# Per-batch conditional GELU MLP with residual connection and layer normalization

A Trainium2 kernel in raw Bass, and a series of changes to it. Each change is traced through the code, then its result is given.

The kernel runs 16 batches of 512 tokens, and every engine but sync reads the batch's condition from `cond_sb` and branches to the NR, TSR, SR or NONE path. Weights, inputs and activations are held as fp32r high and low parts, and `product` sums three matmuls per operand pair into the eight PSUM banks. Scalar makes the high parts of the inputs and the GELU; vector makes their low parts, the residual sum, the statistics and the centring; gpsimd splits most weights, adds the last bias, computes `rstd` and adds beta; sync moves most of the data. Counting semaphores order everything: `take` waits for a count and subtracts it, while semaphores such as `s_split` only grow. The last batch has its own tail, in which vector finishes the fourth tile itself.

## The reference

~~~python
import numpy as np
import jax
import jax.numpy as jnp
def _softmax(x, axis=-1):
    return jax.nn.softmax(x, axis=axis)
def _gelu(x):
    return jax.nn.gelu(x, approximate=True)
def _silu(x):
    return jax.nn.silu(x)
def _sigmoid(x):
    return jax.nn.sigmoid(x)
def _layernorm(x, axis=-1, eps=1e-05):
    m = jnp.mean(x, axis=axis, keepdims=True)
    v = jnp.var(x, axis=axis, keepdims=True)
    return (x - m) / jnp.sqrt(v + eps)
def _scatter_add(tgt, idx, src, axis=0):
    return tgt.at[idx].add(src)
def _segment_sum(src, seg, n):
    return jax.ops.segment_sum(src, seg, n)
kernel_name = 'mk_cond_seq_d1_seqx_r2_a484a7'
def setup_inputs(seed: int=0):
    np.random.seed(seed)
    _w = jnp.asarray
    def _rec_inputs():
        import jax
        import jax.numpy as jnp
        _rk = jax.random.key(seed)
        x = -7.109e-05 + 0.9999 * jax.random.normal(jax.random.fold_in(_rk, 1), (16, 512, 512), jnp.float32)
        _lenS = 512 - jax.random.randint(jax.random.fold_in(_rk, 7), (16,), 0, max(1, 512 // 4) + 1, jnp.int32)
        _lenS2 = 512 - jax.random.randint(jax.random.fold_in(_rk, 8), (16,), 0, max(1, 512 // 4) + 1, jnp.int32)
        itok_B_0_2 = jax.random.randint(jax.random.fold_in(_rk, 11), (16,), 0, 3, jnp.int32)
        return (x, itok_B_0_2)
    x, itok_B_0_2 = _rec_inputs()
    def _L0_cond_setup():
        import jax, jax.numpy as jnp
        import numpy as np
        H = 512
        EPS = 1e-05
        def _gelu(x):
            return jax.nn.gelu(x, approximate=False)
        key = jax.random.key(seed)
        ks = jax.random.split(key, 16)
        s = 1.0 / np.sqrt(H)
        inp = {'x': jax.random.normal(ks[0], (64, 512, H), dtype=jnp.float32), 'condition': jax.random.randint(ks[1], (64,), 0, 3), 'w1_nr': jax.random.normal(ks[2], (H, H), dtype=jnp.float32) * s, 'b1_nr': jnp.zeros((H,), dtype=jnp.float32), 'w2_nr': jax.random.normal(ks[3], (H, H), dtype=jnp.float32) * s, 'b2_nr': jnp.zeros((H,), dtype=jnp.float32), 'w1_tsr': jax.random.normal(ks[4], (H, H), dtype=jnp.float32) * s, 'b1_tsr': jnp.zeros((H,), dtype=jnp.float32), 'w2_tsr': jax.random.normal(ks[5], (H, H), dtype=jnp.float32) * s, 'b2_tsr': jnp.zeros((H,), dtype=jnp.float32), 'w1_sr': jax.random.normal(ks[6], (H, 2 * H), dtype=jnp.float32) * s, 'b1_sr': jnp.zeros((2 * H,), dtype=jnp.float32), 'w2_sr': jax.random.normal(ks[7], (2 * H, H), dtype=jnp.float32) * (1.0 / np.sqrt(2 * H)), 'b2_sr': jnp.zeros((H,), dtype=jnp.float32), 'w3_sr': jax.random.normal(ks[8], (H, H), dtype=jnp.float32) * s, 'b3_sr': jnp.zeros((H,), dtype=jnp.float32), 'gamma': jnp.ones((H,), dtype=jnp.float32), 'beta': jnp.zeros((H,), dtype=jnp.float32)}
        return inp
    _L0_cond_all = _L0_cond_setup()
    _L0_cond_in = {k: v for k, v in _L0_cond_all.items() if k in ('w1_nr', 'b1_nr', 'w2_nr', 'b2_nr', 'w1_tsr', 'b1_tsr', 'w2_tsr', 'b2_tsr', 'w1_sr', 'b1_sr', 'w2_sr', 'b2_sr', 'w3_sr', 'b3_sr', 'gamma', 'beta')}
    del _L0_cond_all
    return {'x': x, 'itok_B_0_2': itok_B_0_2, 'L0_cond_w1_nr': _L0_cond_in['w1_nr'], 'L0_cond_b1_nr': _L0_cond_in['b1_nr'], 'L0_cond_w2_nr': _L0_cond_in['w2_nr'], 'L0_cond_b2_nr': _L0_cond_in['b2_nr'], 'L0_cond_w1_tsr': _L0_cond_in['w1_tsr'], 'L0_cond_b1_tsr': _L0_cond_in['b1_tsr'], 'L0_cond_w2_tsr': _L0_cond_in['w2_tsr'], 'L0_cond_b2_tsr': _L0_cond_in['b2_tsr'], 'L0_cond_w1_sr': _L0_cond_in['w1_sr'], 'L0_cond_b1_sr': _L0_cond_in['b1_sr'], 'L0_cond_w2_sr': _L0_cond_in['w2_sr'], 'L0_cond_b2_sr': _L0_cond_in['b2_sr'], 'L0_cond_w3_sr': _L0_cond_in['w3_sr'], 'L0_cond_b3_sr': _L0_cond_in['b3_sr'], 'L0_cond_gamma': _L0_cond_in['gamma'], 'L0_cond_beta': _L0_cond_in['beta']}
def reference(x, itok_B_0_2, L0_cond_w1_nr, L0_cond_b1_nr, L0_cond_w2_nr, L0_cond_b2_nr, L0_cond_w1_tsr, L0_cond_b1_tsr, L0_cond_w2_tsr, L0_cond_b2_tsr, L0_cond_w1_sr, L0_cond_b1_sr, L0_cond_w2_sr, L0_cond_b2_sr, L0_cond_w3_sr, L0_cond_b3_sr, L0_cond_gamma, L0_cond_beta):
    import jax
    import jax.numpy as jnp
    def _L0_cond_ref(x, condition, w1_nr, b1_nr, w2_nr, b2_nr, w1_tsr, b1_tsr, w2_tsr, b2_tsr, w1_sr, b1_sr, w2_sr, b2_sr, w3_sr, b3_sr, gamma, beta):
        import jax, jax.numpy as jnp
        import numpy as np
        H = 512
        EPS = 1e-05
        def _gelu(x):
            return jax.nn.gelu(x, approximate=False)
        out_nr = _gelu(jnp.einsum('bth,hk->btk', x, w1_nr) + b1_nr)
        out_nr = jnp.einsum('bth,hk->btk', out_nr, w2_nr) + b2_nr
        out_tsr = _gelu(jnp.einsum('bth,hk->btk', x, w1_tsr) + b1_tsr)
        out_tsr = jnp.einsum('bth,hk->btk', out_tsr, w2_tsr) + b2_tsr
        h = _gelu(jnp.einsum('bth,hk->btk', x, w1_sr) + b1_sr)
        h = _gelu(jnp.einsum('bth,hk->btk', h, w2_sr) + b2_sr)
        out_sr = jnp.einsum('bth,hk->btk', h, w3_sr) + b3_sr
        c = condition[:, None, None]
        out = jnp.where(c == 0, out_nr, jnp.where(c == 1, out_tsr, jnp.where(c == 2, out_sr, jnp.zeros_like(x))))
        y = x + out
        mu = jnp.mean(y, axis=-1, keepdims=True)
        var = jnp.mean((y - mu) ** 2, axis=-1, keepdims=True)
        return (y - mu) * jax.lax.rsqrt(var + EPS) * gamma + beta
    x = _L0_cond_ref(x, itok_B_0_2, L0_cond_w1_nr, L0_cond_b1_nr, L0_cond_w2_nr, L0_cond_b2_nr, L0_cond_w1_tsr, L0_cond_b1_tsr, L0_cond_w2_tsr, L0_cond_b2_tsr, L0_cond_w1_sr, L0_cond_b1_sr, L0_cond_w2_sr, L0_cond_b2_sr, L0_cond_w3_sr, L0_cond_b3_sr, L0_cond_gamma, L0_cond_beta)
    return x
_drawn_inputs = setup_inputs
def setup_inputs(seed=0):
    import zlib
    import numpy as np
    out = dict(_drawn_inputs(seed))
    spreads = {'L0_cond_b1_nr': (0.0, 0.1),
     'L0_cond_b2_nr': (0.0, 0.1),
     'L0_cond_b1_tsr': (0.0, 0.332),
     'L0_cond_b2_tsr': (0.0, 0.1),
     'L0_cond_b1_sr': (0.0, 0.319),
     'L0_cond_b2_sr': (0.0, 0.1),
     'L0_cond_b3_sr': (0.0, 0.1),
     'L0_cond_gamma': (1.0, 0.2),
     'L0_cond_beta': (0.0, 0.1)}
    factors = {}
    for name, (base, spread) in spreads.items():
        noise = np.random.default_rng([zlib.crc32(name.encode()), seed]).standard_normal(out[name].shape)
        drawn = base * np.exp(spread * noise) if base else spread * noise
        out[name] = jnp.asarray(drawn.astype(out[name].dtype))
    for name, factor in factors.items():
        out[name] = (out[name] * factor).astype(out[name].dtype)
    return out
~~~

## The kernel

This version passes the check below.

~~~python
from contextlib import ExitStack
import concourse.bass as bass
from concourse import mybir
P = 128
NBATCH = 16
T = 512
H = 512
HC = H // P
TT = T // P
EPS = 1e-5
NR, TSR, SR, NONE = 0, 1, 2, 3
W1, W2, W3 = {NR: 0, SR: 8, TSR: 28}, {NR: 4, SR: 16, TSR: 32}, {SR: 24}
N_WCHUNK = 36
PAIRS = {"nr": (0, 4), "sr1": (4, 4), "sr2": (8, 4), "sr3": (12, 2), "tsr": (14, 4)}
B1, B2 = {NR: 0, TSR: 4, SR: 8}, {SR: 16}
N_BCOL = 20
R_GAMMA, R_BETA, N_ROW = 3, 4, 5
POOL_FIRST = [("sr1", 0), ("sr1", 1)]
POOL_SR = [("sr2", 0), ("sr1", 2), ("sr1", 3), ("sr2", 1), ("sr2", 2), ("sr2", 3), ("sr3", 0), ("sr3", 1)]
POOL_TSR = [("tsr", n) for n in range(4)]
POOL_ALL = POOL_SR + POOL_TSR
ORDER = ([(0, 0), (0, 1), (1, 0), (1, 1), (2, 0), (3, 0), (2, 1), (3, 1)] +
         [(j, t) for t in (2, 3) for j in range(4)])
ORDER_SR = [(j, t) for j in range(2) for t in range(TT)] + [(j, t) for t in range(TT) for j in (2, 3)]
FINISHED_BY_OTHERS_END = 3
N_WARM, N_WARM_SHORT = 9, 14
def conditional_mlp(nc, x, x_t, cond, weights, bias_cols, rows, out):
    fp32, fp32r, i32 = mybir.dt.float32, mybir.dt.float32r, mybir.dt.int32
    ALU, ACT = mybir.AluOpType, mybir.ActivationFunctionType
    ctx = ExitStack()
    with ctx:
        def sb(name, shape, dt=fp32):
            return ctx.enter_context(nc.sbuf_tensor(name, shape, dt))
        def sem(name):
            return ctx.enter_context(nc.semaphore(name))
        w_place = (nc.sbuf_base + 31) // 32 * 32
        sb("w_slab", [P, N_WCHUNK, H])
        w_raw = nc.alloc_sbuf_tensor_at("w_raw", [P, N_WCHUNK, H], fp32, offset=w_place)
        w_lo = nc.alloc_sbuf_tensor_at("w_lo", [P, N_WCHUNK, H], fp32r, offset=w_place)
        w_hi = sb("w_hi", [P, N_WCHUNK, H], fp32r)
        stage = sb("stage", [P, 2, 2, T])
        x_hi = sb("x_hi", [P, HC, T], fp32r)
        x_lo = sb("x_lo", [P, HC, T], fp32r)
        g_hi = sb("g_hi", [P, 4, T], fp32r)
        g_lo = sb("g_lo", [P, 4, T], fp32r)
        y = sb("y", [P, TT, H])
        row = sb("row", [P, N_ROW, H])
        bcol = sb("bcol", [P, N_BCOL])
        cond_sb = sb("cond_sb", [1, NBATCH + 1], i32)
        bn = sb("bn", [P, TT, 6])
        mv = sb("mv", [P, TT, 2])
        var_eps = sb("var_eps", [P, TT])
        rstd = sb("rstd", [P, TT])
        power = sb("power", [P, TT])
        unused = sb("unused", [1, 1])
        bank = [ctx.enter_context(nc.psum_tensor(f"bank{i}", [P, 512], fp32)) for i in range(8)]
        g_hi32 = g_hi[:, :, :].bitcast(fp32)
        ones = nc.const_aps.tensor(1.0, [P, 512], mybir.dt.bfloat16)
        x_hi32 = x_hi[:, :, :].bitcast(fp32)
        w_hi32 = w_hi[:, :, :].bitcast(fp32)
        s_cond, s_pad = sem("s_cond"), sem("s_pad")
        s_const = sem("s_const")
        s_rows = sem("s_rows")
        s_power = sem("s_power")
        s_x_piece = [sem(f"s_x_piece{c}") for c in range(2)]
        s_w_piece = [sem(f"s_w_piece{c}") for c in range(2)]
        s_loaded = {(g, n): sem(f"s_loaded_{g}_{n}") for g, (_, count) in PAIRS.items()
                    for n in range(1 if g == "nr" else 0, count)}
        s_full = [sem(f"s_full{f}") for f in range(2)]
        s_stage = [sem(f"s_stage{f}") for f in range(2)]
        s_hi = sem("s_hi")
        s_first, s_first_w, s_nr = sem("s_first"), sem("s_first_w"), sem("s_nr")
        s_split = {g: sem(f"s_split_{g}") for g in ("sr1", "sr2", "sr3", "tsr")}
        s_x01, s_x23 = sem("s_x01"), sem("s_x23")
        s_h, s_g, s_gs = sem("s_h"), sem("s_g"), sem("s_gs")
        s_y, s_acc = sem("s_y"), sem("s_acc")
        s_row = [sem(f"s_x_row{t}") for t in range(TT)]
        s_xb, s_ev, s_bn, s_mv = sem("s_xb"), sem("s_ev"), sem("s_bn"), sem("s_mv")
        s_moments, s_var = sem("s_moments"), sem("s_var")
        s_own = sem("s_own")
        s_rstd, s_rstd_end = sem("s_rstd"), sem("s_rstd_end")
        s_v, s_v_end = sem("s_v"), sem("s_v_end")
        s_n = sem("s_n")
        s_fin, s_fin_end = sem("s_fin"), sem("s_fin_end")
        s_out = [sem(f"s_out{t}") for t in range(TT)]
        def take(eng, s, n=1):
            eng.wait_ge(s, n)
            eng.sem_inc(s, -n)
        def dispatch(eng, c, body):
            with eng.If_cmp(c, NR, "IS_EQ"):
                body(NR)
            with eng.Else():
                with eng.If_cmp(c, SR, "IS_EQ"):
                    body(SR)
                with eng.Else():
                    with eng.If_cmp(c, TSR, "IS_EQ"):
                        body(TSR)
                    with eng.Else():
                        body(NONE)
        def first_condition(eng):
            eng.wait_ge(s_cond, 16)
            eng.wait_ge(s_pad, 1)
            c = eng.alloc_register(f"condition_{eng.engine.name}")
            eng.reg_load(c, cond_sb[0:1, 0:1])
            return c
        def batch(eng, c, b, step):
            def read_next():
                nxt = cond_sb[0:1, b + 1:b + 2] if isinstance(b, int) else cond_sb[0:1, bass.ds(b + 1, 1)]
                eng.reg_load(c, nxt)
            dispatch(eng, c, lambda kind: step(kind, read_next))
        def n_hidden(kind):
            return {NR: 4, TSR: 4, SR: 8, NONE: 0}[kind]
        def hidden_bank(kind, j):
            if kind != SR:
                return j
            return (3, 2)[j] if j < 2 else 4 + (j - 2) % 4
        def pair(item):
            group, n = item
            first = 2 * (PAIRS[group][0] + n)
            return slice(first, first + 2)
        block = ctx.enter_context(nc.Block())
        @block.sync
        def _(eng):
            x_rows = x.rearrange("b (p c) h -> b p c h", c=TT)
            out_rows = out.rearrange("b (p c) h -> b p c h", c=TT)
            x_halves = x_t.rearrange("b f p n -> (b f) p n")
            def load_pair(item):
                group, n = item
                eng.dma_start(w_raw[:, pair(item), :], weights[PAIRS[group][0] + n].rearrange("p (c n) -> p c n", c=2)
                              ).then_inc(s_loaded[item], 16)
            def tile_of(dram, b, t):
                return dram[bass.ds(b, 1), :, t, :].rearrange("a p h -> p (a h)")
            def store(b, t, finished=s_fin):
                take(eng, finished)
                eng.dma_start(tile_of(out_rows, b, t), y[:, t, :]).then_inc(s_out[t], 16)
            def load_row(b, t):
                eng.dma_start(y[:, t, :], tile_of(x_rows, b, t)).then_inc(s_row[t], 16)
            def load_x(half, f):
                eng.dma_start(stage[:, f, :, :], half.rearrange("p (c n) -> p c n", c=2)).then_inc(s_full[f], 16)
            for c in range(2):
                n = slice(c * T, c * T + T)
                eng.dma_start(stage[:, 0, c, :], x_halves[0][:, n]).then_inc(s_x_piece[c], 16)
                eng.dma_start(w_raw[:, c, :], weights[0][:, n]).then_inc(s_w_piece[c], 16)
            load_x(x_halves[1], 1)
            load_pair(("nr", 1))
            eng.dma_start(bcol[:, :], bias_cols).then_inc(s_const, 16)
            for item in [("nr", 2), ("nr", 3)] + POOL_FIRST:
                load_pair(item)
            eng.dma_start(row[:, :, :].rearrange("p r h -> p (r h)"), rows.rearrange("r h -> (r h)").partition_broadcast(P)
                          ).then_inc(s_rows, 16)
            for f in range(2):
                take(eng, s_stage[f])
                load_x(x_halves[2 + f], f)
            for t in range(TT):
                load_row(0, t)
            landed = POOL_FIRST + POOL_ALL
            for item in POOL_ALL:
                eng.wait_ge(s_loaded[landed[landed.index(item) - 2]], 16)
                load_pair(item)
            def step(b, last=False):
                if not last:
                    for f in range(2):
                        take(eng, s_stage[f])
                        load_x(x_halves[bass.ds(b * 2 + (2 + f), 1), :, :].rearrange("a p n -> p (a n)"), f)
                def reload(t):
                    take(eng, s_out[t], 16)
                    load_row(b, t)
                for t in range(TT):
                    store(b - 1, t)
                    if t >= 2:
                        reload(t - 2)
                reload(2)
                reload(3)
            with eng.Fori(1, NBATCH - 1) as b:
                step(b)
            step(NBATCH - 1, True)
            for t in range(TT):
                store(NBATCH - 1, t, s_fin if t < FINISHED_BY_OTHERS_END else s_fin_end)
            for t in range(TT):
                take(eng, s_out[t], 16)
        @block.tensor
        def _(eng):
            def product(dst, a_hi, a_lo, b_hi, b_lo, first, final):
                eng.matmul(dst, a_hi, b_hi, start=first, stop=False)
                eng.matmul(dst, a_hi, b_lo, start=False, stop=False)
                return eng.matmul(dst, a_lo, b_hi, start=False, stop=final)
            def layer1(kind, j):
                dst, n = bank[hidden_bank(kind, j)][:, :], bass.ts(j % HC, P)
                for c in range(HC):
                    w = W1[kind] + HC * (j // HC) + c
                    sums = product(dst, w_hi[:, w, n], w_lo[:, w, n], x_hi[:, c, :], x_lo[:, c, :], c == 0, c == HC - 1)
                sums.then_inc(s_h, 1)
            def layer2_sr(j, i):
                w, n = W2[SR] + j, bass.ts(i, P)
                return product(bank[i][:, :], w_hi[:, w, n], w_lo[:, w, n], g_hi[:, j % 4, :], g_lo[:, j % 4, :], j == 0, j == 7)
            def last_layer(w, order, claim):
                seen = 0
                for j, t in order:
                    if j == seen:
                        take(eng, s_gs)
                        seen += 1
                    if claim and j == 0:
                        take(eng, s_acc)
                    n = bass.ts(t, P)
                    sums = product(bank[4 + t][:, :], g_hi[:, j, n], g_lo[:, j, n], w_hi[:, w + j, :], w_lo[:, w + j, :],
                                   j == 0, j == HC - 1)
                    if j == HC - 1:
                        sums.then_inc(s_y, 1)
            def x_taken(f):
                eng.sem_inc(s_stage[f], 1)
            def part(j, c, which):
                dst, n, w = bank[j][:, :], bass.ts(j, P), W1[NR] + c
                a, b = (w_lo if which == 2 else w_hi), (x_lo if which == 1 else x_hi)
                return eng.matmul(dst, a[:, w, n], b[:, c, :], start=c == 0 and which == 0, stop=c == HC - 1 and which == 2)
            def step(kind, read_next):
                if kind == NR:
                    take(eng, s_x01, 1)
                    for c in range(2):
                        eng.wait_ge(s_first, c + 1)
                        eng.wait_ge(s_first_w, c + 1)
                        for which in range(3):
                            if which == 1:
                                if c == 0:
                                    eng.wait_ge(s_nr, 1)
                                else:
                                    take(eng, s_x01, 1)
                                    x_taken(0)
                            if which == 2:
                                eng.wait_ge(s_nr, 2 + c)
                            for j in range(HC):
                                part(j, c, which)
                        if c == 0:
                            read_next()
                    take(eng, s_x23, 1)
                    for c in (2, 3):
                        if c == 3:
                            take(eng, s_x23, 1)
                            x_taken(1)
                        eng.wait_ge(s_first, 3 + c)
                        if c == 2:
                            eng.wait_ge(s_nr, 4)
                        for j in range(2):
                            part(j, c, 0)
                            part(j, c, 1)
                        eng.wait_ge(s_nr, 3 + c)
                        for j in range(2):
                            sums = part(j, c, 2)
                            if c == 3:
                                sums.then_inc(s_h, 1)
                    for j in (2, 3):
                        for c in (2, 3):
                            for which in range(3):
                                sums = part(j, c, which)
                        sums.then_inc(s_h, 1)
                    eng.wait_ge(s_nr, 8)
                    last_layer(W2[kind], ORDER, claim=True)
                    return
                take(eng, s_x01, 2)
                x_taken(0)
                take(eng, s_x23, 2)
                x_taken(1)
                if kind == NONE:
                    read_next()
                    return
                if kind == TSR:
                    eng.wait_ge(s_split["tsr"], 4)
                    for j in range(HC):
                        layer1(kind, j)
                        if j == 0:
                            read_next()
                    last_layer(W2[kind], ORDER, claim=True)
                    return
                eng.wait_ge(s_split["sr1"], 2)
                for j in range(4):
                    if j >= 2:
                        take(eng, s_acc)
                    layer1(kind, j)
                    if j == 0:
                        read_next()
                for first in (0, 2, 4):
                    eng.wait_ge(s_split["sr2"], first // 2 + 1)
                    for j in (first, first + 1):
                        if j != 1:
                            take(eng, s_gs)
                        for i in range(HC):
                            if j == 0 and i == 2:
                                take(eng, s_gs)
                            layer2_sr(j, i)
                    if first < 4:
                        for j in (first + 4, first + 5):
                            if j < 6:
                                take(eng, s_acc)
                            eng.wait_ge(s_split["sr1"], 4)
                            layer1(kind, j)
                eng.wait_ge(s_split["sr2"], 4)
                take(eng, s_gs, 2)
                for i in range(HC):
                    layer2_sr(6, i)
                    layer2_sr(7, i).then_inc(s_h, 1)
                eng.wait_ge(s_split["sr3"], 2)
                last_layer(W3[SR], ORDER_SR, claim=False)
            for _ in range(N_WARM):
                eng.matmul(bank[7][:, :], ones[:, 0:P], ones, start=True, stop=True)
            for _ in range(N_WARM_SHORT):
                eng.matmul(bank[7][:, 0:P], ones[:, 0:P], ones[:, 0:P], start=True, stop=True)
            eng.sem_inc(s_acc, 4)
            eng.sem_inc(s_x01, 1)
            eng.sem_inc(s_x23, 1)
            cond_of = first_condition(eng)
            def kinds(b):
                def read_next():
                    eng.reg_load(cond_of, cond_sb[0:1, bass.ds(b + 1, 1)])
                def body(kind):
                    with nc.body(f"tensor_kind_{kind}", valid_engines=[eng.engine]):
                        ahead = eng.mark_branch_hint_location()
                        step(kind, read_next)
                        eng.br("tensor_kinds_end").branch_hint(ahead)
                def test(kind, otherwise):
                    eng.br_cmp(cond_of, kind, on_true=f"tensor_kind_{kind}", on_false=otherwise, comp_op="IS_EQ")
                test(NR, "tensor_not_nr")
                body(NR)
                with nc.body("tensor_not_nr", valid_engines=[eng.engine]):
                    test(SR, "tensor_not_sr")
                body(SR)
                with nc.body("tensor_not_sr", valid_engines=[eng.engine]):
                    test(TSR, f"tensor_kind_{NONE}")
                body(TSR)
                body(NONE)
                nc.switch_bb("tensor_kinds_end")
            with eng.Fori(0, NBATCH) as b:
                kinds(b)
        @block.scalar
        def _(eng):
            def gelu(psum, slot, col, landed=1):
                if landed:
                    take(eng, s_h, landed)
                b = bcol[:, col:col + 1]
                eng.activation(g_hi[:, slot, :], psum, ACT.Gelu, bias=b)
                eng.activation(psum, psum, ACT.Gelu, bias=b).then_inc(s_g, 1)
            def split_x(f):
                take(eng, s_full[f], 16)
                eng.copy(x_hi[:, 2 * f:2 * f + 2, :], stage[:, f, :, :]).then_inc(s_hi, 1)
            def body(kind, read_next, last):
                read_next()
                for j in range(n_hidden(kind)):
                    gelu(bank[hidden_bank(kind, j)][:, :], j % 4, B1[kind] + j)
                if kind == SR:
                    for i in range(HC):
                        gelu(bank[i][:, :], i, B2[SR] + i, (1, 1, 2, 0)[i])
                if not last:
                    split_x(0)
                    split_x(1)
                for t in range(FINISHED_BY_OTHERS_END if last else TT):
                    take(eng, s_v)
                    if kind != NONE:
                        eng.sem_inc(s_acc, 1)
                    take(eng, s_rstd)
                    eng.activation(y[:, t, :], y[:, t, :], ACT.Copy, scale=rstd[:, t:t + 1]).then_inc(s_n, 1)
            eng.dma_start(cond_sb[:, 0:NBATCH], cond.rearrange("(a b) -> a b", a=1)).then_inc(s_cond, 16)
            eng.wait_ge(s_power, 1)
            eng.activation(unused[0:1, :], power[0:1, 0:1], ACT.Gelu)
            def hi(dst, src, landed):
                eng.wait_ge(landed, 16)
                eng.copy(dst, src).then_inc(s_first, 1)
            for c in range(2):
                hi(x_hi[:, c, :], stage[:, 0, c, :], s_x_piece[c])
            for c in (2, 3):
                hi(x_hi[:, c, :], stage[:, 1, c - 2, :], s_full[1])
            eng.sem_inc(s_full[1], -16)
            for c in (2, 3):
                hi(w_hi[:, c, :], w_raw[:, c, :], s_loaded["nr", 1])
            for n in (2, 3):
                hi(w_hi[:, pair(("nr", n)), :], w_raw[:, pair(("nr", n)), :], s_loaded["nr", n])
            eng.wait_ge(s_const, 16)
            cond_of = first_condition(eng)
            with eng.Fori(0, NBATCH - 1) as b:
                batch(eng, cond_of, b, lambda kind, read_next: body(kind, read_next, False))
            batch(eng, cond_of, NBATCH - 1, lambda kind, read_next: body(kind, read_next, True))
        @block.vector
        def _(eng):
            def lo_chunk(psum, slot):
                take(eng, s_g)
                eng.tensor_tensor(g_lo[:, slot, :], psum, g_hi32[:, slot, :], ALU.subtract).then_inc(s_gs, 1)
            def split_x(f, done, n):
                c = slice(2 * f, 2 * f + 2)
                take(eng, s_hi)
                eng.tensor_tensor(x_lo[:, c, :], stage[:, f, :, :], x_hi32[:, c, :], ALU.subtract).then_inc(done, n)
            def made_in(kind, t):
                return y[:, t, :] if kind == NONE else bank[4 + t][:, :]
            def residual(kind, t):
                take(eng, s_xb)
                if kind != NONE:
                    take(eng, s_y)
                    eng.tensor_tensor(bank[4 + t][:, :], bank[4 + t][:, :], y[:, t, :], ALU.add).then_inc(s_ev, 1)
            def stats(kind, t):
                if kind != NONE:
                    take(eng, s_ev)
                eng.bn_stats(bn[:, t, :], made_in(kind, t)).then_inc(s_bn, 1)
            def moments(kind, t):
                take(eng, s_bn)
                eng.bn_aggr(mv[:, t, :], bn[:, t, :]).then_inc(s_mv, 1)
            def centre(kind, t, done=s_v):
                eng.scalar_tensor_tensor(out=y[:, t, :], in0=made_in(kind, t), scalar=mv[:, t, 0:1], in1=row[:, R_GAMMA, :],
                                         op0=ALU.subtract, op1=ALU.mult).then_inc(done, 1)
            def variance(t):
                take(eng, s_mv)
                eng.tensor_scalar(var_eps[:, t:t + 1], mv[:, t:t + 1, 1], EPS, None, ALU.add).then_inc(s_var, 1)
            def finish(kind, t):
                take(eng, s_v_end)
                take(eng, s_rstd_end)
                eng.scalar_tensor_tensor(out=y[:, t, :], in0=y[:, t, :], scalar=rstd[:, t:t + 1], in1=row[:, R_BETA, :],
                                         op0=ALU.mult, op1=ALU.add).then_inc(s_fin_end, 1)
            def hidden(kind):
                for j in range(n_hidden(kind)):
                    lo_chunk(bank[hidden_bank(kind, j)][:, :], j % 4)
                if kind == SR:
                    for i in range(HC):
                        lo_chunk(bank[i][:, :], i)
            def body(kind, read_next):
                read_next()
                hidden(kind)
                split_x(0, s_x01, 2)
                split_x(1, s_x23, 2)
                eng.wait_ge(s_rows, 16)
                for t in range(0, TT, 2):
                    residual(kind, t)
                    residual(kind, t + 1)
                    stats(kind, t)
                    stats(kind, t + 1)
                    moments(kind, t)
                    moments(kind, t + 1)
                    take(eng, s_mv, 2)
                    eng.sem_inc(s_moments, 2)
                    centre(kind, t)
                    centre(kind, t + 1)
            def body_end(kind, read_next):
                hidden(kind)
                residual(kind, 0)
                stats(kind, 0)
                residual(kind, 1)
                moments(kind, 0)
                stats(kind, 1)
                variance(0)
                centre(kind, 0)
                moments(kind, 1)
                residual(kind, 2)
                variance(1)
                centre(kind, 1)
                stats(kind, 2)
                moments(kind, 2)
                variance(2)
                centre(kind, 2)
                residual(kind, 3)
                stats(kind, 3)
                moments(kind, 3)
                variance(3)
                centre(kind, 3, s_v_end)
                finish(kind, 3)
            eng.memset(cond_sb[0:1, NBATCH:NBATCH + 1], 0).then_inc(s_pad, 1)
            def lo(dst, raw, hi32, n_first, done):
                if n_first:
                    eng.wait_ge(s_first, n_first)
                eng.tensor_tensor(dst, raw, hi32, ALU.subtract).then_inc(done, 1)
            def x_low(c, n_first, done):
                lo(x_lo[:, c, :], stage[:, c // 2, c % 2, :], x_hi32[:, c, :], n_first, done)
            def w_low(c, n_first):
                lo(w_lo[:, c, :], w_raw[:, c, :], w_hi32[:, c, :], n_first, s_nr)
            for c in range(2):
                eng.wait_ge(s_w_piece[c], 16)
                eng.tensor_copy(w_hi[:, c, :], w_raw[:, c, :]).then_inc(s_first_w, 1)
                x_low(c, c + 1, (s_nr, s_x01)[c])
                eng.wait_ge(s_first_w, c + 1)
                w_low(c, 0)
            x_low(2, 3, s_nr)
            x_low(3, 4, s_x23)
            w_low(2, 5)
            w_low(3, 6)
            for n in (2, 3):
                w_low(pair(("nr", n)), 5 + n)
            cond_of = first_condition(eng)
            with eng.Fori(0, NBATCH - 1) as b:
                batch(eng, cond_of, b, body)
            batch(eng, cond_of, NBATCH - 1, body_end)
        @block.gpsimd
        def _(eng):
            def split_hi(item):
                c = pair(item)
                eng.wait_ge(s_loaded[item], 16)
                eng.tensor_scalar(w_hi[:, c, :], w_raw[:, c, :], 1.0, 0.0, ALU.mult, ALU.add).then_inc(s_own, 1)
            def split_lo(item):
                c = pair(item)
                take(eng, s_own)
                eng.tensor_tensor(w_lo[:, c, :], w_raw[:, c, :], w_hi32[:, c, :], ALU.subtract).then_inc(s_split[item[0]], 1)
            def split(item):
                split_hi(item)
                split_lo(item)
            def add_bias(kind):
                for t in range(TT):
                    take(eng, s_row[t], 16)
                    if kind == NONE:
                        eng.sem_inc(s_xb, 1)
                    else:
                        eng.tensor_tensor(y[:, t, :], y[:, t, :], row[:, kind, :], ALU.add).then_inc(s_xb, 1)
            def deviations(t, n):
                take(eng, s_moments, n)
                eng.tensor_scalar(var_eps[:, t:t + n], mv[:, t:t + n, 1], EPS, None, ALU.add).then_inc(s_var, n)
                take(eng, s_var, n)
                eng.tensor_tensor(rstd[:, t:t + n], var_eps[:, t:t + n], power[:, t:t + n], ALU.pow).then_inc(s_rstd, n)
            def deviation_end(t, done=s_rstd):
                take(eng, s_var)
                eng.tensor_tensor(rstd[:, t:t + 1], var_eps[:, t:t + 1], power[:, t:t + 1], ALU.pow).then_inc(done, 1)
            def shift(t):
                take(eng, s_n)
                eng.tensor_tensor(y[:, t, :], y[:, t, :], row[:, R_BETA, :], ALU.add).then_inc(s_fin, 1)
            def deviations_of_all():
                for t in (0, 2):
                    deviations(t, 2)
            def shift_all():
                for t in range(TT):
                    shift(t)
            def bias(kind, read_next):
                read_next()
                add_bias(kind)
            def bias_end(kind, read_next):
                add_bias(kind)
            eng.memset(power[:, :], -0.5).then_inc(s_power, 1)
            eng.wait_ge(s_power, 1)
            for item in POOL_FIRST:
                split(item)
            eng.wait_ge(s_rows, 16)
            cond_of = first_condition(eng)
            cond_of_0 = eng.alloc_register("first_condition_Pool")
            eng.reg_load(cond_of_0, cond_sb[0:1, 0:1])
            def first(kind, read_next):
                read_next()
                add_bias(kind)
                if kind == NR:
                    deviations(0, 2)
                    split_hi(POOL_SR[0])
                    deviations(2, 2)
                    split_lo(POOL_SR[0])
                    for item in POOL_SR[1:6]:
                        split(item)
                    shift_all()
                    for item in POOL_SR[6:]:
                        split(item)
                elif kind == SR:
                    for item in POOL_SR:
                        split(item)
                    deviations_of_all()
                    shift_all()
                elif kind == TSR:
                    for item in POOL_TSR:
                        split(item)
                    deviations_of_all()
                    shift_all()
                    for item in POOL_SR:
                        split(item)
                else:
                    deviations_of_all()
                    shift_all()
                    for item in POOL_SR:
                        split(item)
            batch(eng, cond_of, 0, first)
            batch(eng, cond_of, 1, bias)
            with eng.If_cmp(cond_of_0, TSR, "IS_NE"):
                for item in POOL_TSR:
                    split(item)
            with eng.Fori(2, NBATCH - 1) as b:
                deviations_of_all()
                shift_all()
                batch(eng, cond_of, b, bias)
            deviations_of_all()
            shift_all()
            batch(eng, cond_of, NBATCH - 1, bias_end)
            deviation_end(0)
            deviation_end(1)
            shift(0)
            deviation_end(2)
            shift(1)
            shift(2)
            deviation_end(3, s_rstd_end)
def kernel(x, itok_B_0_2, L0_cond_w1_nr, L0_cond_b1_nr, L0_cond_w2_nr, L0_cond_b2_nr, L0_cond_w1_tsr, L0_cond_b1_tsr,
           L0_cond_w2_tsr, L0_cond_b2_tsr, L0_cond_w1_sr, L0_cond_b1_sr, L0_cond_w2_sr, L0_cond_b2_sr, L0_cond_w3_sr,
           L0_cond_b3_sr, L0_cond_gamma, L0_cond_beta):
    import numpy as np
    import concourse.bacc as bacc
    from concourse.bass_utils import run_bass_kernel_spmd
    x = np.ascontiguousarray(x)
    def by_column(w):
        h, n = w.shape
        return np.asarray(w).reshape(P, HC, n // H, H).transpose(1, 2, 0, 3).reshape(-1, P, H)
    def by_half(w):
        h, n = w.shape
        return np.asarray(w).reshape(P, HC, n // H, H).transpose(2, 1, 0, 3).reshape(-1, P, H)
    def by_chunk(w):
        return np.asarray(w).reshape(-1, P, H)
    chunks = np.concatenate([
        by_column(L0_cond_w1_nr), by_chunk(L0_cond_w2_nr), by_half(L0_cond_w1_sr), by_chunk(L0_cond_w2_sr),
        by_chunk(L0_cond_w3_sr), by_column(L0_cond_w1_tsr), by_chunk(L0_cond_w2_tsr)])
    arrays = {
        "x": x,
        "x_t": np.ascontiguousarray(
            x.reshape(NBATCH, P, TT, P, HC).transpose(0, 4, 3, 2, 1).reshape(NBATCH, 2, 2, P, T).transpose(0, 1, 3, 2, 4)
        ).reshape(NBATCH, 2, P, 2 * T),
        "cond": np.ascontiguousarray(itok_B_0_2),
        "weights": np.ascontiguousarray(chunks.reshape(N_WCHUNK // 2, 2, P, H).transpose(0, 2, 1, 3)).reshape(-1, P, 2 * H),
        "bias_cols": np.ascontiguousarray(np.concatenate([
            np.asarray(L0_cond_b1_nr), np.asarray(L0_cond_b1_tsr), np.asarray(L0_cond_b1_sr), np.asarray(L0_cond_b2_sr)]).reshape(N_BCOL, P).T),
        "rows": np.stack([np.asarray(a) for a in (L0_cond_b2_nr, L0_cond_b2_tsr, L0_cond_b3_sr, L0_cond_gamma, L0_cond_beta)]),
    }
    nc = bacc.Bacc("TRN2", target_bir_lowering=False, num_devices=1)
    args = [nc.dram_tensor(n, a.shape, mybir.dt.from_np(a.dtype), kind="ExternalInput").ap() for n, a in arrays.items()]
    out = nc.dram_tensor("out", x.shape, mybir.dt.float32, kind="ExternalOutput").ap()
    conditional_mlp(nc, *args, out)
    result = run_bass_kernel_spmd(nc, [arrays], core_ids=[0])
    return result.results[0]["out"]
~~~

## The check

Each version is built for the chip and then run in the instruction-level simulator with its race detector on. The run must end, and the outputs must be finite and agree with the reference within bounds. A version can fail by a data race (a PSUM bank conflict among them), a semaphore race, a deadlock, NaN or inf, wrong values, a read of memory that it has not written, or a refusal by the build. The simulator fills memory that was never written with NaN and refuses most reads of bytes that still belong to an earlier tile.

## Change 1, to the kernel above

~~~diff
--- before.py
+++ after.py
@@ -22,7 +22,7 @@
 ORDER = ([(0, 0), (0, 1), (1, 0), (1, 1), (2, 0), (3, 0), (2, 1), (3, 1)] +
          [(j, t) for t in (2, 3) for j in range(4)])
 ORDER_SR = [(j, t) for j in range(2) for t in range(TT)] + [(j, t) for t in range(TT) for j in (2, 3)]
-FINISHED_BY_OTHERS_END = 3
+FINISHED_BY_OTHERS_END = TT - 1
 N_WARM, N_WARM_SHORT = 9, 14
 def conditional_mlp(nc, x, x_t, cond, weights, bias_cols, rows, out):
     fp32, fp32r, i32 = mybir.dt.float32, mybir.dt.float32r, mybir.dt.int32
@@ -81,7 +81,7 @@
         s_rstd, s_rstd_end = sem("s_rstd"), sem("s_rstd_end")
         s_v, s_v_end = sem("s_v"), sem("s_v_end")
         s_n = sem("s_n")
-        s_fin, s_fin_end = sem("s_fin"), sem("s_fin_end")
+        s_fin, s_fin_end = sem("s_fin"), [sem(f"s_fin_end{h}") for h in range(2)]
         s_out = [sem(f"s_out{t}") for t in range(TT)]
         def take(eng, s, n=1):
             eng.wait_ge(s, n)
@@ -118,6 +118,9 @@
             group, n = item
             first = 2 * (PAIRS[group][0] + n)
             return slice(first, first + 2)
+        halves = [slice(0, H // 2), slice(H // 2, H)]
+        out_end = [out.rearrange("b (p c) h -> b p c h", c=TT)[NBATCH - 1, :, TT - 1, h] for h in halves]
+        y_end = [y[:, TT - 1, h] for h in halves]
         block = ctx.enter_context(nc.Block())
         @block.sync
         def _(eng):
@@ -130,8 +133,8 @@
                               ).then_inc(s_loaded[item], 16)
             def tile_of(dram, b, t):
                 return dram[bass.ds(b, 1), :, t, :].rearrange("a p h -> p (a h)")
-            def store(b, t, finished=s_fin):
-                take(eng, finished)
+            def store(b, t):
+                take(eng, s_fin)
                 eng.dma_start(tile_of(out_rows, b, t), y[:, t, :]).then_inc(s_out[t], 16)
             def load_row(b, t):
                 eng.dma_start(y[:, t, :], tile_of(x_rows, b, t)).then_inc(s_row[t], 16)
@@ -174,10 +177,12 @@
             with eng.Fori(1, NBATCH - 1) as b:
                 step(b)
             step(NBATCH - 1, True)
+            for t in range(TT - 1):
+                store(NBATCH - 1, t)
+            take(eng, s_fin_end[0])
+            eng.dma_start(out_end[0], y_end[0]).then_inc(s_out[TT - 1], 16)
             for t in range(TT):
-                store(NBATCH - 1, t, s_fin if t < FINISHED_BY_OTHERS_END else s_fin_end)
-            for t in range(TT):
-                take(eng, s_out[t], 16)
+                take(eng, s_out[t], 32 if t == TT - 1 else 16)
         @block.tensor
         def _(eng):
             def product(dst, a_hi, a_lo, b_hi, b_lo, first, final):
@@ -376,6 +381,8 @@
             with eng.Fori(0, NBATCH - 1) as b:
                 batch(eng, cond_of, b, lambda kind, read_next: body(kind, read_next, False))
             batch(eng, cond_of, NBATCH - 1, lambda kind, read_next: body(kind, read_next, True))
+            take(eng, s_fin_end[1])
+            eng.dma_start(out_end[1], y_end[1]).then_inc(s_out[TT - 1], 16)
         @block.vector
         def _(eng):
             def lo_chunk(psum, slot):
@@ -405,11 +412,12 @@
             def variance(t):
                 take(eng, s_mv)
                 eng.tensor_scalar(var_eps[:, t:t + 1], mv[:, t:t + 1, 1], EPS, None, ALU.add).then_inc(s_var, 1)
-            def finish(kind, t):
+            def finish(t):
                 take(eng, s_v_end)
                 take(eng, s_rstd_end)
-                eng.scalar_tensor_tensor(out=y[:, t, :], in0=y[:, t, :], scalar=rstd[:, t:t + 1], in1=row[:, R_BETA, :],
-                                         op0=ALU.mult, op1=ALU.add).then_inc(s_fin_end, 1)
+                for h in range(2):
+                    eng.scalar_tensor_tensor(out=y_end[h], in0=y_end[h], scalar=rstd[:, t:t + 1], in1=row[:, R_BETA, halves[h]],
+                                             op0=ALU.mult, op1=ALU.add).then_inc(s_fin_end[h], 1)
             def hidden(kind):
                 for j in range(n_hidden(kind)):
                     lo_chunk(bank[hidden_bank(kind, j)][:, :], j % 4)
@@ -433,6 +441,10 @@
                     eng.sem_inc(s_moments, 2)
                     centre(kind, t)
                     centre(kind, t + 1)
+            def centre_end(kind, t):
+                take(eng, s_mv)
+                eng.sem_inc(s_moments, 1)
+                centre(kind, t)
             def body_end(kind, read_next):
                 hidden(kind)
                 residual(kind, 0)
@@ -440,22 +452,19 @@
                 residual(kind, 1)
                 moments(kind, 0)
                 stats(kind, 1)
-                variance(0)
-                centre(kind, 0)
+                centre_end(kind, 0)
                 moments(kind, 1)
                 residual(kind, 2)
-                variance(1)
-                centre(kind, 1)
+                centre_end(kind, 1)
                 stats(kind, 2)
                 moments(kind, 2)
-                variance(2)
-                centre(kind, 2)
+                centre_end(kind, 2)
                 residual(kind, 3)
                 stats(kind, 3)
                 moments(kind, 3)
                 variance(3)
                 centre(kind, 3, s_v_end)
-                finish(kind, 3)
+                finish(TT - 1)
             eng.memset(cond_sb[0:1, NBATCH:NBATCH + 1], 0).then_inc(s_pad, 1)
             def lo(dst, raw, hi32, n_first, done):
                 if n_first:
@@ -506,9 +515,6 @@
                 eng.tensor_scalar(var_eps[:, t:t + n], mv[:, t:t + n, 1], EPS, None, ALU.add).then_inc(s_var, n)
                 take(eng, s_var, n)
                 eng.tensor_tensor(rstd[:, t:t + n], var_eps[:, t:t + n], power[:, t:t + n], ALU.pow).then_inc(s_rstd, n)
-            def deviation_end(t, done=s_rstd):
-                take(eng, s_var)
-                eng.tensor_tensor(rstd[:, t:t + 1], var_eps[:, t:t + 1], power[:, t:t + 1], ALU.pow).then_inc(done, 1)
             def shift(t):
                 take(eng, s_n)
                 eng.tensor_tensor(y[:, t, :], y[:, t, :], row[:, R_BETA, :], ALU.add).then_inc(s_fin, 1)
@@ -573,13 +579,14 @@
             deviations_of_all()
             shift_all()
             batch(eng, cond_of, NBATCH - 1, bias_end)
-            deviation_end(0)
-            deviation_end(1)
+            deviations(0, 1)
+            deviations(1, 1)
             shift(0)
-            deviation_end(2)
+            deviations(2, 1)
             shift(1)
             shift(2)
-            deviation_end(3, s_rstd_end)
+            take(eng, s_var)
+            eng.tensor_tensor(rstd[:, TT - 1:TT], var_eps[:, TT - 1:TT], power[:, TT - 1:TT], ALU.pow).then_inc(s_rstd_end, 1)
 def kernel(x, itok_B_0_2, L0_cond_w1_nr, L0_cond_b1_nr, L0_cond_w2_nr, L0_cond_b2_nr, L0_cond_w1_tsr, L0_cond_b1_tsr,
            L0_cond_w2_tsr, L0_cond_b2_tsr, L0_cond_w1_sr, L0_cond_b1_sr, L0_cond_w2_sr, L0_cond_b2_sr, L0_cond_w3_sr,
            L0_cond_b3_sr, L0_cond_gamma, L0_cond_beta):
~~~

The last batch's final tile is finished and stored in two column halves, one issued from sync and one from scalar, and its first three tiles get their deviations through `deviations(t, 1)` on gpsimd. Two things are to be checked: whether `s_out[TT - 1]` reaches 32 only once both halves have landed, and whether each `take(eng, s_var)` on gpsimd consumes the increment of the `var_eps` write it needs.

`finish` adds 1 to `s_fin_end[0]` and 1 to `s_fin_end[1]` as its two column writes complete; sync takes the first and scalar the second before issuing a DMA. Each DMA adds 16 to `s_out[TT - 1]`, whose earlier 16 was taken by `reload(3)`, so it starts from 0. The Trainium skill's DMA page says that only a transfer's full 16 shows its data landed. The sum 32 needs both, so this place holds.

For t = 0, 1, 2, `deviations(t, 1)` on gpsimd adds 1 to `s_var` with its `var_eps` write and then runs `take(eng, s_var, n)`. Vector's `variance(3)` also adds 1 to `s_var`. Vector reaches it through `s_xb`, raised in `add_bias` ahead of all three calls, through `s_g` from scalar's GELUs, through `s_y` from tensor, and through its own `s_ev`, `s_bn` and `s_mv`. None of these follows a `deviations` call of this batch.

So gpsimd can stand at the take in `deviations(2, 1)` and pass on vector's 1 while its own add is in flight. That wait has two unordered producers and no longer orders the power after `var_eps[:, 2:3]`.

Verdict: it fails with a semaphore race.

Result: the version failed with a semaphore race.

~~~text
SemaphoreRace: DVE (I-1904) increments semaphore 154:s_var from 0 to 1 and is not ordered after Pool (I-2616)'s wait for it >= 1, which can be met by Pool (I-2614) (incremented it to 1) and also by this update: on hardware the wait may pass after either.
~~~

## Change 2, to the kernel above

~~~diff
--- before.py
+++ after.py
@@ -503,9 +503,7 @@
                         eng.tensor_tensor(y[:, t, :], y[:, t, :], row[:, kind, :], ALU.add).then_inc(s_xb, 1)
             def deviations(t, n):
                 take(eng, s_moments, n)
-                eng.tensor_scalar(var_eps[:, t:t + n], mv[:, t:t + n, 1], EPS, None, ALU.add).then_inc(s_var, n)
-                take(eng, s_var, n)
-                eng.tensor_tensor(rstd[:, t:t + n], var_eps[:, t:t + n], power[:, t:t + n], ALU.pow).then_inc(s_rstd, n)
+                eng.scalar_tensor_tensor(rstd[:, t:t + n], mv[:, t:t + n, 1], EPS, power[:, t:t + n], ALU.add, ALU.pow).then_inc(s_rstd, n)
             def deviation_end(t, done=s_rstd):
                 take(eng, s_var)
                 eng.tensor_tensor(rstd[:, t:t + 1], var_eps[:, t:t + 1], power[:, t:t + 1], ALU.pow).then_inc(done, 1)
~~~

In `deviations`, gpsimd's add of `EPS` into `var_eps` and its power into `rstd` become one `scalar_tensor_tensor` with no step through `s_var`. Two things are to be checked: whether gpsimd accepts `scalar_tensor_tensor` with `ALU.add` and `ALU.pow` on these operands, and whether the increments and takes of `s_var` that remain, in `variance` and `deviation_end`, still match.

The new line in `deviations` has two tensor inputs, `mv[:, t:t + n, 1]` and `power[:, t:t + n]`, with the scalar `EPS` between them and two ALU operations. `eng` there is the engine of `@block.gpsimd`. The kernel's own uses of this form, in `centre` and `finish`, stand in `@block.vector`, and `scalar_tensor_tensor` is an instruction of the Vector engine alone. The two steps it replaces, `tensor_scalar` and `tensor_tensor`, are forms that gpsimd does issue. The first use is laid out by `batch(eng, cond_of, 0, first)`, whose NR branch calls `deviations(0, 2)`.

On `s_var`, `body_end` calls `variance` for t = 0, 1, 2 and 3, adding 1 each time. `deviation_end` is called four times and takes 1 each time. `deviations` now neither adds to nor takes from `s_var`, and it still raises `s_rstd` by `n`. Four increments meet four takes, so this place holds.

The engine decides before any count matters: gpsimd has no such instruction, and the program is refused while it is being built.

Verdict: the build refuses it.

Result: the version was refused by the build.

~~~text
ValueError: I-1991: Engine Pool is invalid for TensorScalarPtr instruction. Must be DVE. A scalar_tensor_tensor runs only on the Vector engine (DVE), and the compiler refuses the program. Use nc.vector.scalar_tensor_tensor
  line 91, in dispatch: body(NR)
  line 110, in <lambda>: dispatch(eng, c, lambda kind: step(kind, read_next))
  line 536, in first: deviations(0, 2)
  line 506, in deviations: eng.scalar_tensor_tensor(rstd[:, t:t + n], mv[:, t:t + n, 1], EPS, power[:, t:t + n], ALU.add, ALU.pow).then_inc(s_rstd, n)
~~~

## Change 3, to the kernel above

~~~diff
--- before.py
+++ after.py
@@ -188,6 +188,8 @@
                 dst, n = bank[hidden_bank(kind, j)][:, :], bass.ts(j % HC, P)
                 for c in range(HC):
                     w = W1[kind] + HC * (j // HC) + c
+                    if kind == SR and j == 0 and c % 2 == 0:
+                        eng.wait_ge(s_split["sr1"], 1 + c // 2)
                     sums = product(dst, w_hi[:, w, n], w_lo[:, w, n], x_hi[:, c, :], x_lo[:, c, :], c == 0, c == HC - 1)
                 sums.then_inc(s_h, 1)
             def layer2_sr(j, i):
@@ -270,7 +272,6 @@
                             read_next()
                     last_layer(W2[kind], ORDER, claim=True)
                     return
-                eng.wait_ge(s_split["sr1"], 2)
                 for j in range(4):
                     if j >= 2:
                         take(eng, s_acc)
~~~

The wait for two `s_split["sr1"]` counts before the SR layer is replaced by waits inside `layer1`, at `c` 0 and 2 of the first hidden chunk. Two things are to be checked: whether each count of `s_split["sr1"]` covers the `w_hi` and `w_lo` chunks multiplied after it, and whether the calls of `layer1` for `j` 1 to 3 are covered by the waits made at `j` 0.

`pair` maps `("sr1", 0)` to chunks 8 and 9 and `("sr1", 1)` to chunks 10 and 11. `split_lo` takes `s_own` from its pair's `w_hi` write, writes `w_lo`, and adds 1 to `s_split["sr1"]` on completion. The Trainium skill's TensorE page makes GPSIMD strict FIFO per Q7 core, and an instruction completes only when all eight cores are done, so count 1 means pair 0 and count 2 means both. With `W1[SR]` = 8, c = 0 and 1 multiply chunks 8 and 9 after the wait for 1, and c = 2 and 3 multiply 10 and 11 after the wait for 2.

For j = 1 to 3, `j // HC` is 0, so the chunks are again 8 to 11. These calls follow j = 0 in tensor's one stream, and `s_split["sr1"]` is only waited on, never lowered. Calls with j of 4 and above use 12 to 15 behind the remaining `eng.wait_ge(s_split["sr1"], 4)`.

The wait at c = 2 falls inside the sum in `bank[3]`, with no other matmul between. Gpsimd splits `POOL_FIRST` waiting on `s_loaded` and on its own `s_power` and `s_own`, and sync issues those loads before its first wait, so no circle forms.

Verdict: it passes the check.

Result: the version passed the check.
